# A change to a kernel

A Trainium2 kernel in raw Bass. Each change is traced through the code before it is run; then its result is given, and at the end why.

## The inputs

From the reference program:

~~~python
kernel_name = 'mk_gps_d2_gnn_r8_13fd0c'
~~~

The reference program's inputs, by name, type and shape:

~~~text
x: float32 [1250, 512]
src: int32 [21250]
dst: int32 [21250]
edge_attr_8: float32 [21250, 8]
L0_gnn_Wq: float32 [512, 512]
L0_gnn_bq: float32 [512]
L0_gnn_Wk: float32 [512, 512]
L0_gnn_bk: float32 [512]
L0_gnn_Wv: float32 [512, 512]
L0_gnn_bv: float32 [512]
L0_gnn_Wo: float32 [512, 512]
L0_gnn_bo: float32 [512]
L0_gnn_ln_att_g: float32 [512]
L0_gnn_ln_att_b: float32 [512]
L0_gnn_ln_ff_g: float32 [512]
L0_gnn_ln_ff_b: float32 [512]
L0_gnn_W1: float32 [1024, 512]
L0_gnn_b1: float32 [1024]
L0_gnn_W2: float32 [512, 1024]
L0_gnn_b2: float32 [512]
L0_mix_Wq: float32 [512, 512]
L0_mix_Wk: float32 [512, 512]
L0_mix_Wv: float32 [512, 512]
L0_mix_W1: float32 [512, 512]
L0_mix_W2: float32 [512, 512]
L0_ffn_W_f: float32 [1024, 512]
L0_ffn_b_f: float32 [512]
L0_ffn_W_i: float32 [1024, 512]
L0_ffn_b_i: float32 [512]
L0_ffn_W_c: float32 [1024, 512]
L0_ffn_b_c: float32 [512]
L0_ffn_W_o: float32 [1024, 512]
L0_ffn_b_o: float32 [512]
L1_gnn_W1: float32 [512, 256]
L1_gnn_b1: float32 [256]
L1_gnn_W2: float32 [256, 512]
L1_gnn_b2: float32 [512]
L1_mix_Wq: float32 [512, 512]
L1_mix_bq: float32 [512]
L1_mix_Wk: float32 [512, 512]
L1_mix_bk: float32 [512]
L1_mix_Wv: float32 [512, 512]
L1_mix_bv: float32 [512]
L1_mix_Wo: float32 [512, 512]
L1_mix_bo: float32 [512]
L1_ffn_Wr0: float32 [512, 4]
L1_ffn_W1_0: float32 [4, 512, 256]
L1_ffn_b1_0: float32 [4, 256]
L1_ffn_W2_0: float32 [4, 256, 512]
L1_ffn_b2_0: float32 [4, 512]
L1_ffn_Wr1: float32 [512, 8]
L1_ffn_W1_1: float32 [8, 512, 256]
L1_ffn_b1_1: float32 [8, 256]
L1_ffn_W2_1: float32 [8, 256, 512]
L1_ffn_b2_1: float32 [8, 512]
~~~

## The kernel

This version passes the check below. Parts that the changes do not touch are left out, as marked.

~~~python
from contextlib import ExitStack, contextmanager
import numpy as np
import concourse.bass as bass
from concourse import mybir
F32 = mybir.dt.float32
F16 = mybir.dt.float16
BF16 = mybir.dt.bfloat16
I32 = mybir.dt.int32
ALU = mybir.AluOpType
ACT = mybir.ActivationFunctionType
AX = mybir.AxisListType
RMAX = bass.bass_isa.ReduceOp.max
P = 128
N = 1250
E = 21250
C = 512
KC = C // P
RT = -(-N // P)
NP = RT * P
LAST = N - (RT - 1) * P
# ... lines 21 to 35 left out
    def semaphore(self, name):
        handle = self.nc.alloc_semaphore(name=name)
        self.used.append(handle)
        yield handle
# ... lines 40 to 107 left out
def transposes(g, name, blocks, dst_of, dtype=F32, per_bank=4, by="vector"):
# ... lines 109 to 112 left out
    with ExitStack() as ctx:
# ... lines 114 to 125 left out
        def copy_out(eng):
            for j, batch in enumerate(batches):
# ... lines 128 to 131 left out
                else:
                    ins = eng.activation(dst_of(j, len(batch)), src, ACT.Copy)
# ... lines 134 to 168 left out
def layer_norm(g, name, src, dst, gain=None, shift=None, loads=(), sq=None):
    nc = g.nc
    with ExitStack() as ctx:
# ... lines 172 to 200 left out
        def _(dve):
            for c, (a, w) in enumerate(COLS):
                dve.wait_ge(s_mean, c + 1)
                dve.tensor_tensor(dst[:, :, a:a + w], src[:, :, a:a + w],
                                  mean[c][:, 0:w].unsqueeze(1).broadcast_to([P, KC, w]),
                                  ALU.subtract).then_inc(s_centred, 1)
# ... lines 207 to 209 left out
            for c, (a, w) in enumerate(COLS):
# ... lines 211 to 213 left out
                dve.tensor_tensor(dst[:, :, a:a + w], dst[:, :, a:a + w],
                                  rstd[:, a:a + w].unsqueeze(1).broadcast_to([P, KC, w]),
                                  ALU.mult).then_inc(s_scaled, 1)
        @block.scalar
        def _(act):
# ... lines 219 to 224 left out
            if gain is not None:
                act.wait_ge(s_scaled, len(COLS))
                for k in range(KC):
                    act.activation(dst[:, k, :], dst[:, k, :], ACT.Identity, scale=gain[:, k:k + 1],
# ... lines 229 to 240 left out
def where(n):
    m, c = divmod(n, len(COLS))
    return m, slice(COLS[c][0], COLS[c][0] + COLS[c][1])
# ... lines 244 to 286 left out
def sort_edges(g, src_d, dst_d, attr_d, src_by_tile_d, table, tile_node):
    nc = g.nc
    with ExitStack() as ctx:
        def sb(name, shape, dt=F32):
            return ctx.enter_context(nc.sbuf_tensor(name, shape, dt))
        src_i = sb("src_i", [P, ET], I32)
        part_i = sb("part_i", [P, 2, ET], I32)
# ... lines 294 to 298 left out
        dst_i = sb("dst_i", [P, ET], I32)
# ... lines 300 to 308 left out
        tiles_i = sb("tiles_i", [P, RT], I32)
# ... lines 310 to 313 left out
        before = sb("before", [P, RT])
        start_i = sb("start_i", [P, 2, RT * ET], I32)
# ... lines 316 to 321 left out
        pos_i = sb("pos_i", [P, ET], I32)
        KT = 21
        keys = sb("keys", [P, 2, KT * P], I32)
        blank = sb("blank", [P, ST, FIELDS])
        with g.semaphore("edges_in") as edges_in, nc.Block() as block:
# ... lines 327 to 332 left out
            def _(dve):
# ... lines 334 to 340 left out
                dve.tensor_copy(edge[:, :, 1].bitcast(I32), src_i[:, :])
                dve.tensor_copy(edge[:, :, 2].bitcast(I32), dst_i[:, :])
# ... lines 343 to 351 left out
            def _(pool):
                pool.memset(blank[:, :, 0:1], 255.0)
                pool.memset(blank[:, :, 1:2].bitcast(I32), NP - 1)
# ... lines 355 to 386 left out
        with ExitStack() as inner:
# ... lines 388 to 396 left out
            def _(dve):
                dve.wait_ge(summed, 1)
                steps = [
# ... lines 400 to 405 left out
                    lambda: dve.tensor_tensor(first_tile[:, :], tiles_end[:, :], tiles[:, :], ALU.subtract),
                    lambda: dve.scalar_tensor_tensor(base[:, :], first_tile[:, :], float(P), bank[:, 1, 0:RT],
                                                     ALU.mult, ALU.add),
                    lambda: dve.tensor_tensor(before[:, :], run[:, :, ET - 1], total[:, :], ALU.subtract),
                    lambda: dve.tensor_tensor(base[:, :], base[:, :], before[:, :], ALU.subtract),
                    lambda: dve.tensor_tensor(run[:, :, :], run[:, :, :], count[:, :, :], ALU.subtract),
# ... lines 412 to 434 left out
        with ExitStack() as inner:
# ... lines 436 to 458 left out
            def _(dve):
                for b in range(banks_n):
                    n = min(per_bank, ET - b * per_bank)
                    ts = slice(b * per_bank, b * per_bank + n)
                    dve.wait_ge(found, b + 1)
                    dve.tensor_tensor(picked[:, ts, :, :],
                                      bank[b][:, 0:n * 2 * RT].rearrange("p (t a h) -> p t a h", a=2, h=RT),
                                      is_hi[:, ts, :].unsqueeze(2).broadcast_to([P, n, 2, RT]), ALU.mult)
                g.link(dve, dve.memset(rank[:, :], 0.0))
                for i, (a, n) in enumerate(chunks):
                    dve.wait_ge(keyed[i % 2], 16 * (i // 2 + 1))
                    for t in range(a, a + n):
                        ins = dve.scalar_tensor_tensor(same[:, :], keys[:, i % 2, (t - a) * P:(t - a + 1) * P],
                                                       src_f[:, t:t + 1], g.above[:, :], ALU.is_equal, ALU.mult,
# ... lines 473 to 477 left out
                g.link(dve, dve.scalar_tensor_tensor(pos[:, :], digits[:, :, 0], float(P), digits[:, :, 1],
                                                     ALU.mult, ALU.add))
                g.link(dve, dve.tensor_tensor(pos[:, :], pos[:, :], rank[:, :], ALU.add))
                dve.tensor_copy(pos_i[:, :], pos[:, :])
        with g.semaphore("scattered") as scattered, nc.Block() as block:
            @block.gpsimd
            def _(pool):
                for t in range(ET):
                    pool.indirect_dma_start(
                        table, bass.IndirectOffsetOnAxis(ap=pos_i[:, t:t + 1], axis=0),
# ... lines 488 to 492 left out
def edge_scores(g, sorted_e, q_table, k_table, score):
    nc = g.nc
    R = 4
    with ExitStack() as ctx:
        idx = ctx.enter_context(nc.sbuf_tensor("score_idx", [P, R, 2], I32))
# ... lines 498 to 506 left out
        def _(pool):
            with pool.Fori(0, ST - R + 1, R) as t0:
                for i in range(R):
                    t = t0 + i
                    wait_apart(pool, passed, free, t + 1)
                    pool.tensor_copy(idx[:, i, :], sorted_e[:, bass.ds(t, 1), 1:3].bitcast(I32)
                                     .rearrange("p a f -> p (a f)")).then_inc(indexed, 1)
                    wait_apart(pool, passed, indexed, t + 1)
                    for rows, table, f in ((q_rows, q_table, 0), (k_rows, k_table, 1)):
                        pool.indirect_dma_start(rows[:, i, :], None, table,
                                                bass.IndirectOffsetOnAxis(ap=idx[:, i, f:f + 1], axis=0)
                                                ).then_inc(gathered[i], 16)
        @block.vector
        def _(dve):
            for i in range(R):
                dve.memset(q_rows[:, i, 0:1], 0.0).then_inc(free, 1)
            with dve.Fori(0, ST - R + 1, R) as t0:
                for i in range(R):
                    t = t0 + i
                    dve.wait_ge(gathered[i], t0 * (32 // R) + 32)
                    dve.tensor_tensor(q_rows[:, i, :], q_rows[:, i, :], k_rows[:, i, :],
                                      ALU.mult).then_inc(multiplied, 1)
                    dve.wait_ge(multiplied, t + 1)
                    dve.tensor_reduce(score[:, bass.ds(t, 1), :].rearrange("p a h -> p (a h)"),
# ... lines 531 to 537 left out
        def sb(name, shape):
            return ctx.enter_context(nc.sbuf_tensor(f"{tag}_{name}", shape, F32))
# ... lines 540 to 577 left out
def segment_softmax_weights(g, sorted_e, score, table, p_table):
    nc = g.nc
    with ExitStack() as ctx:
        def sb(name, shape, dt=F32):
            return ctx.enter_context(nc.sbuf_tensor(name, shape, dt))
        key = sb("key", [P, ST + 2])
        edge_key_i = sb("edge_key_i", [P, 2], I32)
# ... lines 585 to 606 left out
        on_vector(g, [
            lambda dve: dve.tensor_copy(key[:, 1:ST + 1], sorted_e[:, :, 1].bitcast(I32)),
# ... lines 609 to 612 left out
            lambda dve: dve.tensor_scalar(start_f[:, :], start_f[:, :], -BIG, None, ALU.mult),
            lambda dve: dve.tensor_scalar(start_b[:, :], start_b[:, :], -BIG, None, ALU.mult),
            lambda dve: dve.scalar_tensor_tensor(s_f[:, :, :], score[:, :, :].rearrange("p t h -> p h t"),
                                                 float(D) ** -0.5,
                                                 sorted_e[:, :, 3:3 + H].rearrange("p t h -> p h t"),
                                                 ALU.mult, ALU.add),
# ... lines 619 to 622 left out
        on_vector(g, [
            lambda dve: dve.tensor_tensor(peak_f[:, :, :], peak_f[:, :, :], peak_b[:, :, ::-1], ALU.max),
            lambda dve: dve.tensor_tensor(s_f[:, :, :], s_f[:, :, :], peak_f[:, :, :], ALU.subtract),
# ... lines 626 to 637 left out
def aggregate(g, name, lo, dst, tile_node, rows_table, width, weight, acc):
    nc = g.nc
    R = 4
    extra = H if weight is not None else 1
    W = width + extra
    with ExitStack() as ctx:
        def sb(n, shape, dt=F32):
            return ctx.enter_context(nc.sbuf_tensor(f"{name}_{n}", shape, dt))
        def sem(n):
            return ctx.enter_context(g.semaphore(f"{name}_{n}"))
        idx = sb("idx", [P, R], I32)
# ... lines 649 to 656 left out
        def _(pool):
            with pool.Fori(0, ST - R + 1, R) as t0:
                for i in range(R):
                    t = t0 + i
                    wait_apart(pool, passed, free, t + 1)
                    pool.tensor_copy(idx[:, i:i + 1], dst[:, bass.ds(t, 1)]).then_inc(indexed, 1)
                    wait_apart(pool, passed, indexed, t + 1)
                    pool.indirect_dma_start(rows[:, i, 0:width], None, rows_table,
                                            bass.IndirectOffsetOnAxis(ap=idx[:, i:i + 1], axis=0)
                                            ).then_inc(gathered[i], 16)
        @block.vector
        def _(dve):
# ... lines 669 to 671 left out
            def prepare(t0, i):
# ... lines 673 to 675 left out
                else:
                    dve.wait_ge(gathered[i], t0 * (16 // R) + 16)
                    w_t = weight[:, bass.ds(t, 1), :].rearrange("p a h -> p (a h)")
                    dve.tensor_tensor(rows[:, i, 0:width].rearrange("p (h d) -> p h d", h=H),
                                      rows[:, i, 0:width].rearrange("p (h d) -> p h d", h=H),
                                      w_t.unsqueeze(2).broadcast_to([P, H, D]), ALU.mult)
                    dve.tensor_copy(rows[:, i, width:], w_t)
                dve.tensor_scalar(onehot[:, i, :], g.numbers_f[:, :], lo[:, bass.ds(t, 1)], None,
                                  ALU.is_equal).then_inc(ready, 1)
            def add(t0, i):
                t = t0 + i
                node = dve.value_load(tile_node[0:1, bass.ds(t, 1)], min_val=0, max_val=RT - 1)
                dve.wait_ge(summed, t + 1)
                dve.wait_ge(free, t + R)
                at = acc[:, bass.ds(node * W, W)]
# ... lines 691 to 708 left out
def kernel_body(nc, d, out):
    g = Ctx(nc)
    with ExitStack() as life:
        def sb(name, shape, dt=F32, scope=life):
            return scope.enter_context(nc.sbuf_tensor(name, shape, dt))
# ... lines 714 to 722 left out
        g.numbers = sb("numbers", [P, P], I32)
        g.numbers_f = sb("numbers_f", [P, P])
        g.sel = sb("sel", [8, 8, P])
        tile_node = sb("tile_node", [1, ST], I32)
        lo_t = sb("lo_t", [P, ST])
        dst_t = sb("dst_t", [P, ST], I32)
# ... lines 729 to 735 left out
        with ExitStack() as s0:
            tile_f = sb("tile_f", [1, ST], scope=s0)
            g.tile_numbers = sb("tile_numbers", [1, ST], scope=s0)
            tile_i = sb("tile_i", [1, ST], I32, scope=s0)
# ... lines 740 to 770 left out
        with ExitStack() as s0:
# ... lines 772 to 775 left out
            on_vector(g, [lambda dve: dve.tensor_copy(lo_t[:, :], by_tile[:, :, 0]),
                          lambda dve: dve.tensor_copy(dst_t[:, :], by_tile[:, :, 2].bitcast(I32))])
            aggregate(g, "attend", lo_t, dst_t, tile_node, v_table, C, weight, agg)
        with ExitStack() as s0:
# ... lines 780 to 793 left out
            gate = sb("gate", [P, 2, 512], scope=s0)
# ... lines 795 to 797 left out
            on_vector(g, [
# ... lines 799 to 801 left out
                lambda dve, r=r: dve.tensor_tensor(
                    acc[:, r, 0:C].rearrange("p (h e) -> p h e", h=H),
                    acc[:, r, 0:C].rearrange("p (h e) -> p h e", h=H),
                    denom[:, r, :].unsqueeze(2).broadcast_to([P, H, D]), ALU.mult) for r in range(RT)])
# ... lines 806 to 814 left out
            with ExitStack() as s1:
# ... lines 816 to 831 left out
                def _(act):
                    for n in range(len(groups)):
# ... lines 834 to 838 left out
                        act.activation(gate[:, n % 2, 0:w], banks[n % 4][:, 0:w], ACT.Sigmoid,
                                       bias=b1[:, m:m + 1]).then_inc(gated, 1)
                @block.vector
                def _(dve):
                    for n in range(len(groups)):
                        m, cs = where(n)
                        w = cs.stop - cs.start
                        dve.wait_ge(gated, n + 1)
                        dve.scalar_tensor_tensor(hid[:, m, cs], banks[n % 4][:, 0:w], b1[:, m:m + 1],
                                                 gate[:, n % 2, 0:w], ALU.add, ALU.mult).then_inc(emptied, 1)
            def add_ff(dve, n, bank):
                m, cs = where(n)
                return dve.scalar_tensor_tensor(x2[:, m, cs], bank, b2[:, m:m + 1], x2[:, m, cs], ALU.add, ALU.add)
            products(g, "ff2", linear(w2, hid, C, HID // P), add_ff)
            on_vector(g, [lambda dve: dve.tensor_tensor(x[:, :, :], x[:, :, :], x2[:, :, :], ALU.add)])
        att.close()
        g.end_phase()
        linear_attention_0(g, d, x, xn)
        g.end_phase()
        lstm(g, d, x, xn)
        g.end_phase()
        layer_1(g, d, x, xn, lo_t, dst_t, tile_node, r_table)
        with g.semaphore("result_out") as done, nc.Block() as block:
            @block.sync
            def _(sp):
                sp.dma_start(out, x[:, :, :].rearrange("p k n -> p (k n)")).then_inc(done, 16)
                sp.wait_ge(done, 16)
def linear_attention_0(g, d, x, xn):
    nc = g.nc
    with ExitStack() as s0:
        def sb(name, shape, dt=F32, scope=s0):
            return scope.enter_context(nc.sbuf_tensor(name, shape, dt))
        wa = sb("m_wa", [P, KC, C])
        wb = sb("m_wb", [P, KC, C])
        wc = sb("m_wc", [P, KC, C])
        rows = sb("m_rows", [P, RT, C])
        feat = sb("m_feat", [P, KC, NP])
        v = sb("m_v", [P, RT, C])
        qt = sb("m_qt", [P, KC, NP])
        context = sb("m_context", [P, KC, C])
        small = sb("m_small", [P, 3, RT])
        kmax = sb("m_kmax", [P, KC])
        ksum = sb("m_ksum", [P, KC])
        flat = lambda w: w[:, :, :].rearrange("p k n -> p (k n)")
        transfer(g, "m_w", [(flat(wa), d["m_Wq"]), (flat(wb), d["m_Wk"]), (flat(wc), d["m_Wv"])])
        products(g, "m_q", rows_of(wa, xn), lambda e, n, bank: e.activation(rows[:, n, :], bank, ACT.Copy),
                 by="scalar")
        products(g, "m_k", linear(wb, xn),
                 lambda e, n, bank: e.activation(feat[:, where(n)[0], where(n)[1]], bank, ACT.Copy),
                 by="scalar", loads=[(flat(wa), d["m_W1"])])
        products(g, "m_v", rows_of(wc, xn), lambda e, n, bank: e.activation(v[:, n, :], bank, ACT.Copy),
                 by="scalar", loads=[(flat(wb), d["m_W2"])])
        on_vector(g, [
            lambda dve: dve.tensor_reduce(small[:, 0, :], rows[:, :, :], AX.X, ALU.max, negate=True),
            lambda dve: dve.tensor_reduce(kmax[:, :], feat[:, :, 0:N], AX.X, ALU.max, negate=True),
            lambda dve: dve.memset(small[:, 1, :], 0.0)])
        on_scalar(g, "m_exp", [
            lambda act, r=r: act.activation(rows[:, r, :], rows[:, r, :], ACT.Exp, bias=small[:, 0, r:r + 1],
                                            accum_out=small[:, 1, r:r + 1]) for r in range(RT)] + [
            lambda act, k=k: act.activation(feat[:, k, 0:N], feat[:, k, 0:N], ACT.Exp, bias=kmax[:, k:k + 1],
                                            accum_out=ksum[:, k:k + 1]) for k in range(KC)])
        on_vector(g, [
            lambda dve: dve.memset(feat[:, :, N:], 0.0),
            lambda dve: dve.reciprocal(ksum[:, :], ksum[:, :]),
            lambda dve: dve.reciprocal(small[:, 2, :], small[:, 1, :])] + [
            lambda dve, r=r: dve.tensor_scalar(rows[:, r, :], rows[:, r, :], small[:, 2, r:r + 1],
                                               float(C) ** -0.5, ALU.mult, ALU.mult) for r in range(RT)])
        transposes(g, "m_q_turn", [rows[:, r, k * P:(k + 1) * P] for r in range(RT) for k in range(KC)],
                   lambda j, n: qt[:, :, j * P:(j + 1) * P], per_bank=KC)
        transposes(g, "m_k_turn", [feat[:, k, r * P:(r + 1) * P] for r in range(RT) for k in range(KC)],
                   lambda j, n: rows[:, j, :].rearrange("p (k n) -> p k n", k=KC), per_bank=KC)
        products(g, "m_context",
                 [[(rows[:, r, k * P:(k + 1) * P], v[:, r, :]) for r in range(RT)] for k in range(KC)],
                 lambda e, n, bank: e.tensor_scalar(context[:, n, :], bank, ksum[:, n:n + 1], None, ALU.mult))
        y, u = v[:, :, :].rearrange("p r c -> p (r c)").rearrange("p (k n) -> p k n", k=KC), feat
        def residual(dve, n, bank):
            m, cs = where(n)
            return dve.tensor_tensor(y[:, m, cs], bank, xn[:, m, cs], ALU.add)
        products(g, "m_attn", linear(context, qt), residual)
        products(g, "m_w1", linear(wa, y),
                 lambda e, n, bank: e.tensor_copy(u[:, where(n)[0], where(n)[1]], bank))
        def add_out(dve, n, bank):
            m, cs = where(n)
            return dve.tensor_tensor(x[:, m, cs], bank, x[:, m, cs], ALU.add)
        products(g, "m_w2", linear(wb, u), add_out)
# ... lines 924 to 930 stand in the diff
    with ExitStack() as s0:
        def sb(name, shape, dt=F32, scope=s0):
# ... lines 933 to 940 stand in the diff
            bits = sb("l_bits", [P, 1], I32, scope=s1)
            expo = sb("l_expo", [P, 1], scope=s1)
            squares = xp[:, :, :].rearrange("p n m -> p (n m)")[:, 0:KC * NP].rearrange("p (k n) -> p k n", k=KC)
            layer_norm(g, "l_ln", x, h, sq=squares,
                       loads=[(wh[:, :, :, :].rearrange("p k m n -> p (k m n)"), d["l_Wh"])])
            on_vector(g, [
                lambda dve: dve.tensor_reduce(top[:, 0:1], wh[:, :, :, :].rearrange("p k m n -> p (k m n)"), AX.X,
                                              ALU.max, apply_absolute_value=True),
                lambda dve: dve.tensor_scalar(top[:, 0:1], top[:, 0:1], 2.0 ** -20, None, ALU.max)])
            with nc.Block() as block:
                @block.gpsimd
                def _(pool):
                    pool.partition_all_reduce(top[:, 1:2], top[:, 0:1], P, RMAX)
            on_vector(g, [
                lambda dve: dve.tensor_scalar(bits[:, :], top[:, 1:2].bitcast(I32), 23, None,
# ... lines 956 to 970 stand in the diff
                    for gate in range(GATES):
                        v = wh[:, k, :, :].rearrange("p a n -> p (a n)").rearrange(
                            "p (a q r) -> p a q r", q=GATES, r=32)[:, :, gate, :]
                        o = w16[:, :, k, :, :].rearrange("p a j (b q r) -> p a (j b) q r", q=GATES,
                                                         r=32)[:, :, :, gate, :]
                        s = scale[:, 0:1] if gate < 3 else scale[:, 1:2]
                        if part == 0:
                            parts.append(lambda dve, o=o, v=v, s=s: dve.tensor_scalar(
                                o[:, 0], v, s, None, ALU.mult))
                        else:
                            parts.append(lambda dve, o=o, v=v, s=s: dve.scalar_tensor_tensor(
                                o[:, 1], v, s, o[:, 0], ALU.mult, ALU.subtract))
            on_vector(g, parts)
        with ExitStack() as s1:
            wx = sb("l_wx", [P, KC, GATES * C], scope=s1)
            bias = sb("l_bias", [P, M16], scope=s1)
            transfer(g, "l_wx_in", [(wx[:, :, :].rearrange("p k n -> p (k n)"), d["l_Wx"]), (bias[:, :], d["l_b"])])
            groups = [[(wx[:, k, gate * C + j * P:gate * C + (j + 1) * P], h[:, k, a:a + n]) for k in range(KC)]
# ... lines 989 to 995 stand in the diff
        turn = sb("l_turn", [P, 2, 2, 8, SLOT])
        z = sb("l_z", [P, 2, 8])
        th = sb("l_th", [P, 2, 8])
        gi = sb("l_gi", [P, KC])
        gf = sb("l_gf", [P, KC])
# ... lines 1001 to 1012 stand in the diff
        @block.tensor
        def _(pe):
            def rows(par, q, k, first=False, signal=None):
                for part in range(2):
                    for j in range(4):
                        mm = pe.matmul(banks[par][q][32 * j:32 * j + 2, 0:256], hp[:, par, k, :],
                                       w16[:, part, k, j, 256 * q:256 * q + 256],
                                       start=first and part == 0, stop=k == KC - 1 and part == 1)
                if signal is not None:
                    mm.then_inc(signal, 1)
            def step(t, par):
                pe.wait_ge(s_h[0], t + 1)
                rows(par, 0, 0, first=True)
                rows(par, 0, 1)
                rows(par, 1, 0, first=True)
                pe.wait_ge(s_h[1], t + 1)
                rows(par, 0, 2)
                rows(par, 0, 3, signal=s_gates[0])
                rows(par, 1, 1)
                rows(par, 1, 2)
                rows(par, 1, 3, signal=s_gates[1])
            with pe.Fori(0, N, 2) as t:
                step(t, 0)
                step(t + 1, 1)
        @block.scalar
        def _(act):
            act.preload_act_table(ACT.Tanh)
            def lay_input(t, par):
                act.activation(turn[:, par, :, :, 0],
                               xp[:, bass.ds(t, 1), :].rearrange("p a (q m) -> p (a q) m", q=2),
                               ACT.Copy).then_inc(s_input, 1)
# ... lines 1044 to 1054 stand in the diff
                step(t, 0)
                step(t + 1, 1)
        @block.vector
        def _(dve):
            for par in range(2):
                for q in range(2):
                    dve.memset(banks[par][q][:, :], 0.0)
            g.link(dve, dve.memset(c[:, :], 0.0))
            dve.memset(turn[:, :, :, :, :], 0.0).then_inc(s_clean, 1)
            dve.memset(hp[:, 0, 0:2, :], 0.0).then_inc(s_h[0], 1)
            dve.memset(hp[:, 0, 2:4, :], 0.0).then_inc(s_h[1], 1)
            def to_columns(t, par, q):
                dve.wait_ge(s_gates[q], t + 1)
                dve.transpose(turn[:, par, q, :, 1:33],
                              banks[par][q][:, 0:256].rearrange("p (m r) -> p m r", r=32)).then_inc(s_turned[q], 1)
# ... lines 1070 to 1111 stand in the diff
    W = 257
    with ExitStack() as s0:
        def sb(name, shape, dt=F32, scope=s0):
            return scope.enter_context(nc.sbuf_tensor(name, shape, dt))
        w1 = sb("c_w1", [P, KC, 256])
        b1 = sb("c_b1", [P, 256])
        w2 = sb("c_w2", [P, 2, C])
        b2 = sb("c_b2", [1, C])
        r = sb("c_r", [P, RT, 256])
        rt = sb("c_rt", [P, 2, NP])
        edges_t = sb("c_edges_t", [1, NP])
        layer_norm(g, "ln1", x, xn, loads=[(flat(w1), d["c_W1"]), (b1[:, :], d["c_b1"].partition_broadcast(P)),
                                           (flat(w2), d["c_W2"]), (b2[:, :], d["c_b2"])])
        tables(g, "r", xn, [w1], [b1[:, :]], [r_table], relu=True)
        acc = sb("c_acc", [P, RT * W])[:, :]
        aggregate(g, "conv", lo_t, dst_t, tile_node, r_table, 256, None, acc)
        transfer(g, "r_in", [(r[:, :, :], r_table.rearrange("(r p) f -> p r f", p=P))])
        a3 = acc.rearrange("p (r w) -> p r w", w=W)
        on_vector(g, [lambda dve: dve.tensor_tensor(r[:, :, :], r[:, :, :], a3[:, :, 0:256], ALU.add),
                      lambda dve: dve.tensor_scalar(a3[:, :, 256:257], a3[:, :, 256:257], 1.0, None, ALU.add)])
        transposes(g, "c_turn", [r[:, i, k * P:(k + 1) * P] for i in range(RT) for k in range(2)],
                   lambda j, n: rt[:, :, j * P:(j + 1) * P], per_bank=2)
        transposes(g, "c_edges_turn", [a3[:, i, 256:257] for i in range(RT)],
                   lambda j, n: edges_t[:, j * 4 * P:(j * 4 + n) * P].rearrange("p (n m) -> p n m", m=P))
        groups = [[(w2[:, k, m * P:(m + 1) * P], rt[:, k, a:a + n]) for k in range(2)]
                  + [(b2[:, m * P:(m + 1) * P], edges_t[:, a:a + n])] for m in range(KC) for a, n in COLS]
        def add(dve, n, bank):
            m, cs = where(n)
            return dve.tensor_tensor(x[:, m, cs], bank, x[:, m, cs], ALU.add)
        products(g, "c_w2_gemm", groups, add)
    g.end_phase()
    with ExitStack() as s0:
        def sb(name, shape, dt=F32, scope=s0):
            return scope.enter_context(nc.sbuf_tensor(name, shape, dt))
        wq, wk, wv, wo = [sb(f"a_w{n}", [P, KC, C]) for n in "qkvo"]
        bk, bv = sb("a_bk", [P, C]), sb("a_bv", [P, C])
        bq, bo = sb("a_bq", [P, KC]), sb("a_bo", [P, KC])
        q, q_low = sb("a_q", [P, KC, NP]), sb("a_q_low", [P, KC, NP])
        k, k_low = sb("a_k", [P, RT, C]), sb("a_k_low", [P, RT, C])
        v = sb("a_v", [P, RT, C])
        kv, ks = sb("a_kv", [P, KC, P]), sb("a_ks", [P, KC, P])
        o, inv = q_low, xn
        transfer(g, "a_w", [(flat(w), d[f"a_W{n}"]) for w, n in ((wq, "q"), (wk, "k"), (wv, "v"), (wo, "o"))]
                 + [(bk[:, :], d["a_bk"].partition_broadcast(P)), (bv[:, :], d["a_bv"].partition_broadcast(P)),
                    (bq[:, :], d["a_bq"]), (bo[:, :], d["a_bo"])])
        def q_parts(dve, n, bank):
            m, cs = where(n)
            dve.tensor_scalar(q_low[:, m, cs], bank, bq[:, m:m + 1], 0.0, ALU.add, ALU.min)
            return dve.tensor_scalar(q[:, m, cs], bank, bq[:, m:m + 1], 0.0, ALU.add, ALU.max)
        products(g, "a_q_gemm", linear(wq, xn), q_parts)
        products(g, "a_k_gemm", rows_of(wk, xn),
                 lambda e, n, bank: e.tensor_tensor(k[:, n, :], bank, bk[:, :], ALU.add))
        products(g, "a_v_gemm", rows_of(wv, xn),
                 lambda e, n, bank: e.tensor_tensor(v[:, n, :], bank, bv[:, :], ALU.add))
        on_vector(g, [lambda dve: dve.tensor_scalar(k_low[:, :, :], k[:, :, :], 0.0, None, ALU.min),
                      lambda dve: dve.tensor_scalar(k[:, :, :], k[:, :, :], 0.0, None, ALU.max)])
        on_scalar(g, "a_exp", [lambda act: act.activation(k_low[:, :, :], k_low[:, :, :], ACT.Exp),
                               lambda act: act.activation(q_low[:, :, :], q_low[:, :, :], ACT.Exp)])
        on_vector(g, [lambda dve: dve.tensor_tensor(k[:, :, :], k[:, :, :], k_low[:, :, :], ALU.add),
                      lambda dve: dve.tensor_tensor(q[:, :, :], q[:, :, :], q_low[:, :, :], ALU.add),
                      lambda dve: dve.memset(kv[:, :, :], 0.0), lambda dve: dve.memset(ks[:, :, :], 0.0)])
        true = [P] * (RT - 1) + [LAST]
        pairs = [[(k[0:n, i, j * P:(j + 1) * P], v[0:n, i, j * P:(j + 1) * P]) for i, n in enumerate(true)]
                 for j in range(KC)]
        sums = [[(k[0:n, i, j * P:(j + 1) * P], g.ones[0:n, :]) for i, n in enumerate(true)] for j in range(KC)]
        def diagonal(dve, n, bank):
            dst = (kv if n < KC else ks)[:, n % KC, :]
            dve.tensor_copy(dst[0:D, 0:D], bank[0:D, 0:D])
            return dve.tensor_copy(dst[D:P, D:P], bank[D:P, D:P])
        products(g, "a_kv_gemm", pairs + sums, diagonal)
        over = [[(kv[:, j, :], q[:, j, a:a + n])] for j in range(KC) for a, n in COLS]
        under = [[(ks[:, j, :], q[:, j, a:a + n])] for j in range(KC) for a, n in COLS]
        products(g, "a_under", under,
                 lambda e, n, bank: e.tensor_scalar(inv[:, where(n)[0], where(n)[1]], bank, 1e-6, None, ALU.add))
        on_vector(g, [lambda dve: dve.reciprocal(inv[:, :, :], inv[:, :, :])])
        products(g, "a_over", over,
                 lambda e, n, bank: e.tensor_tensor(o[:, where(n)[0], where(n)[1]], bank,
                                                    inv[:, where(n)[0], where(n)[1]], ALU.mult))
        def add_o(dve, n, bank):
            m, cs = where(n)
# ... lines 1192 to 1200 left out
def experts(g, d, level, n_e, src, dst):
    nc = g.nc
    F = 256 // P
    with ExitStack() as s0:
        def sb(name, shape, dt=F32):
            return s0.enter_context(nc.sbuf_tensor(f"e{level}_{name}", shape, dt))
# ... lines 1207 to 1220 left out
        on_vector(g, [
            lambda dve: dve.tensor_reduce(one[:, :], prob[:, :, :], AX.X, ALU.max),
            lambda dve: dve.tensor_tensor(prob[:, :, :], prob[:, :, :], wide(one[:, :]), ALU.subtract)])
        on_scalar(g, f"e{level}_exp", [lambda act: act.activation(prob[:, :, :], prob[:, :, :], ACT.Exp)])
        def greatest(first):
            return [
                lambda dve: dve.tensor_reduce(one[:, :], left[:, :, :], AX.X, ALU.max),
                lambda dve: dve.tensor_tensor(eq[:, :, :], left[:, :, :], wide(one[:, :]), ALU.is_equal),
                lambda dve: dve.tensor_tensor(eq[:, :, :], eq[:, :, :],
                                              prio[:, :].unsqueeze(1).broadcast_to([P, RT, n_e]), ALU.mult),
                lambda dve: dve.tensor_reduce(one[:, :], eq[:, :, :], AX.X, ALU.max),
                lambda dve: dve.tensor_tensor(eq[:, :, :], eq[:, :, :], wide(one[:, :]), ALU.is_equal),
                lambda dve: dve.scalar_tensor_tensor(left[:, :, :], eq[:, :, :], -2.0, left[:, :, :],
                                                     ALU.mult, ALU.add),
                (lambda dve: dve.tensor_copy(mask[:, :, :], eq[:, :, :])) if first else
                (lambda dve: dve.tensor_tensor(mask[:, :, :], mask[:, :, :], eq[:, :, :], ALU.add))]
        on_vector(g, [
            lambda dve: dve.tensor_reduce(one[:, :], prob[:, :, :], AX.X, ALU.add),
            lambda dve: dve.reciprocal(one[:, :], one[:, :]),
            lambda dve: dve.tensor_tensor(prob[:, :, :], prob[:, :, :], wide(one[:, :]), ALU.mult),
            lambda dve: dve.tensor_copy(left[:, :, :], prob[:, :, :]),
            lambda dve: dve.tensor_scalar(prio[:, :], g.numbers_f[:, 0:n_e], -1.0, float(n_e), ALU.mult, ALU.add),
# ... lines 1243 to 1291 left out
        def _(act):
            for n, (a, w, e) in enumerate(turns):
# ... lines 1294 to 1296 left out
                act.activation(p_all[:, n % 2, 0:w], spread[0][:, 0:w], ACT.Copy)
                act.activation(m_all[:, n % 2, 0:w], spread[1][:, 0:w], ACT.Copy).then_inc(sem["copied"], 1)
# ... lines 1299 to 1304 left out
        def _(dve):
            for n, (a, w, e) in enumerate(turns):
                dve.wait_ge(sem["copied"], n + 1)
                dve.wait_ge(sem["hidden"], n + 1)
                for f in range(F):
                    ins = dve.tensor_tensor(masked[:, n % 2, f, 0:w], h_bank[f][:, 0:w], m_all[:, n % 2, 0:w],
                                            ALU.mult)
# ... lines 1312 to 1315 left out
                for f in range(F):
                    ins = dve.tensor_tensor(hid[:, n % 2, f, 0:w], masked[:, n % 2, f, 0:w],
                                            p_all[:, n % 2, 0:w], ALU.mult)
# ... lines 1319 to 1324 left out
def kernel(**inputs):
# ... lines 1326 to 1335 left out
    x[:N] = a["x"]
    src = np.full(EP, NP - 1, np.int32)
# ... lines 1338 to 1380 left out
    return np.ascontiguousarray(r.reshape(P, KC, NP).transpose(1, 0, 2).reshape(C, NP).T[:N])
~~~

## The check

Each version is built for the chip and then run in the instruction-level simulator with its race detector on. The run must end, and the outputs must be finite and agree with the reference within bounds. A version can fail by a data race, a semaphore race, a deadlock, NaN or inf, wrong values, a read of memory that it has not written, or a refusal by the build. The simulator fills memory that was never written with NaN and refuses most reads of bytes that still belong to an earlier tile.

## Change 1, to the kernel above

~~~diff
--- before.py
+++ after.py
@@ -924,7 +924,7 @@
         on_vector(g, [lambda dve: dve.tensor_tensor(x[:, :, :], x[:, :, :], y, ALU.add)])
 GATES = 4
 M16 = KC * GATES
-H_SCALE = 2.0 ** 13
+Z_BITS = 20
 SLOT = 33
 def lstm(g, d, x, h):
     nc = g.nc
@@ -933,8 +933,8 @@
             return scope.enter_context(nc.sbuf_tensor(name, shape, dt))
         xp = sb("l_xp", [P, NP, M16])
         w16 = sb("l_w16", [P, 2, KC, 4, 512], F16)
-        scale = sb("l_scale", [P, 3])
-        scale_x = sb("l_scale_x", [P, 2])
+        scale = sb("l_scale", [P, 2])
+        h_scale = sb("l_h_scale", [P, 2])
         with ExitStack() as s1:
             wh = sb("l_wh", [P, KC, M16, P], scope=s1)
             top = sb("l_top", [P, 2], scope=s1)
@@ -956,15 +956,19 @@
                                               ALU.logical_shift_right),
                 lambda dve: dve.tensor_copy(expo[:, :], bits[:, :]),
                 lambda dve: dve.tensor_scalar(expo[:, :], expo[:, :], -1.0, 127.0 + 127 + 13, ALU.mult, ALU.add),
+                lambda dve: dve.tensor_scalar(expo[:, :], expo[:, :], 127.0 + Z_BITS - 15, None, ALU.max),
                 lambda dve: dve.tensor_copy(bits[:, :], expo[:, :]),
                 lambda dve: dve.tensor_scalar(scale[:, 1:2].bitcast(I32), bits[:, :], 23, None,
                                               ALU.logical_shift_left),
                 lambda dve: dve.tensor_scalar(scale[:, 0:1], scale[:, 1:2], 0.5, None, ALU.mult),
-                lambda dve: dve.tensor_scalar(expo[:, :], expo[:, :], -1.0, 127.0 + 127 - 13, ALU.mult, ALU.add),
+                lambda dve: dve.tensor_scalar(expo[:, :], expo[:, :], -Z_BITS, None, ALU.add),
                 lambda dve: dve.tensor_copy(bits[:, :], expo[:, :]),
-                lambda dve: dve.tensor_scalar(scale[:, 2:3].bitcast(I32), bits[:, :], 23, None,
+                lambda dve: dve.tensor_scalar(h_scale[:, 1:2].bitcast(I32), bits[:, :], 23, None,
                                               ALU.logical_shift_left),
-                lambda dve: dve.tensor_scalar(scale_x[:, :], scale[:, 0:2], H_SCALE, None, ALU.mult)])
+                lambda dve: dve.tensor_scalar(expo[:, :], expo[:, :], -1.0, 127.0 + 127 - 1, ALU.mult, ALU.add),
+                lambda dve: dve.tensor_copy(bits[:, :], expo[:, :]),
+                lambda dve: dve.tensor_scalar(h_scale[:, 0:1].bitcast(I32), bits[:, :], 23, None,
+                                              ALU.logical_shift_left)])
             parts = []
             for part in range(2):
                 for k in range(KC):
@@ -989,7 +993,7 @@
                       for j in range(KC) for gate in range(GATES) for a, n in COLS]
             def scaled(dve, n, bank):
                 m, cs = where(n)
-                s = scale_x[:, 0:1] if m % GATES < 3 else scale_x[:, 1:2]
+                s = 2.0 ** (Z_BITS - 1) if m % GATES < 3 else 2.0 ** Z_BITS
                 return dve.tensor_scalar(xp[:, cs, m], bank, bias[:, m:m + 1], s, ALU.add, ALU.mult)
             products(g, "l_xproj", groups, scaled)
         hp = sb("l_hp", [P, 2, KC, 2], F16)
@@ -1001,12 +1005,14 @@
         go = sb("l_go", [P, KC])
         c = sb("l_c", [P, KC])
         tc = sb("l_tc", [P, KC])
+        full = sb("l_full", [P, 2, KC])
         banks = [[s0.enter_context(nc.psum_tensor(f"l_bank{i}{q}", [P, 512], F32)) for q in range(2)]
                  for i in range(2)]
         def pair(name):
             return [s0.enter_context(g.semaphore(f"l_{name}{q}")) for q in range(2)]
         s_gates, s_turned, s_sum, s_tanh, s_terms, s_cell, s_tcell, s_full, s_h = [
             pair(n) for n in ("gates", "turned", "sum", "tanh", "terms", "cell", "tcell", "full", "h")]
+        s_kept = s0.enter_context(g.semaphore("l_kept"))
         s_input = s0.enter_context(g.semaphore("l_input"))
         s_clean = s0.enter_context(g.semaphore("l_clean"))
         block = s0.enter_context(nc.Block(no_gpsimd_drain=True))
@@ -1044,11 +1050,14 @@
             def step(t, par):
                 for q in range(2):
                     act.wait_ge(s_sum[q], t + 1)
-                    act.activation(th[:, q, :], z[:, q, :], ACT.Tanh, scale=scale[:, 2:3]).then_inc(s_tanh[q], 1)
+                    act.activation(th[:, q, :], z[:, q, :], ACT.Tanh, scale=2.0 ** -Z_BITS).then_inc(s_tanh[q], 1)
                     act.wait_ge(s_cell[q], t + 1)
                     act.activation(tc[:, 2 * q:2 * q + 2], c[:, 2 * q:2 * q + 2], ACT.Tanh,
                                    scale=0.5).then_inc(s_tcell[q], 1)
                 lay_input(t + 1, 1 - par)
+                act.wait_ge(s_full[1], t + 1)
+                act.activation(h[:, :, bass.ds(t, 1)].rearrange("p j a -> p (j a)"), full[:, par, :],
+                               ACT.Copy).then_inc(s_kept, 1)
             act.wait_ge(s_clean, 1)
             lay_input(0, 0)
             with act.Fori(0, N, 2) as t:
@@ -1070,42 +1079,46 @@
             def add_up(t, par, q):
                 dve.wait_ge(s_turned[q], t + 1)
                 dve.tensor_reduce(z[:, q, :], turn[:, par, q, :, 0:3], AX.X, ALU.add).then_inc(s_sum[q], 1)
-            def cell(t, q):
+            def cell_terms(t, q):
                 two = slice(2 * q, 2 * q + 2)
                 gate = th[:, q, :].rearrange("p (j q) -> p j q", q=GATES)
                 dve.wait_ge(s_tanh[q], t + 1)
                 dve.scalar_tensor_tensor(gi[:, two], gate[:, :, 1], 1.0, gate[:, :, 3], ALU.add, ALU.mult)
                 dve.scalar_tensor_tensor(gf[:, two], gate[:, :, 0], 1.0, c[:, two], ALU.add,
                                          ALU.mult).then_inc(s_terms[q], 1)
-                dve.tensor_scalar(go[:, two], gate[:, :, 2], H_SCALE / 2, H_SCALE / 2, ALU.mult, ALU.add)
+            def cell_sum(t, q):
+                two = slice(2 * q, 2 * q + 2)
+                gate = th[:, q, :].rearrange("p (j q) -> p j q", q=GATES)
                 dve.wait_ge(s_terms[q], t + 1)
                 dve.scalar_tensor_tensor(c[:, two], gf[:, two], 0.5, gi[:, two], ALU.mult,
                                          ALU.add).then_inc(s_cell[q], 1)
+                dve.tensor_scalar(go[:, two], gate[:, :, 2], h_scale[:, 0:1], h_scale[:, 0:1], ALU.mult, ALU.add)
             def hidden(t, par, q):
                 two = slice(2 * q, 2 * q + 2)
                 dve.wait_ge(s_tcell[q], t + 1)
-                dve.tensor_tensor(hp[:, 1 - par, two, 0], go[:, two], tc[:, two], ALU.mult)
-                dve.tensor_tensor(h[:, two, bass.ds(t, 1)].rearrange("p j a -> p (j a)"), go[:, two],
-                                  tc[:, two], ALU.mult).then_inc(s_full[q], 1)
+                dve.tensor_tensor(full[:, par, two], go[:, two], tc[:, two], ALU.mult)
+                dve.tensor_tensor(hp[:, 1 - par, two, 0], go[:, two], tc[:, two], ALU.mult).then_inc(s_full[q], 1)
                 dve.wait_ge(s_full[q], t + 1)
-                dve.tensor_tensor(hp[:, 1 - par, two, 1],
-                                  h[:, two, bass.ds(t, 1)].rearrange("p j a -> p (j a)"),
-                                  hp[:, 1 - par, two, 0], ALU.subtract).then_inc(s_h[q], 1)
+                dve.tensor_tensor(hp[:, 1 - par, two, 1], full[:, par, two], hp[:, 1 - par, two, 0],
+                                  ALU.subtract).then_inc(s_h[q], 1)
             def step(t, par):
                 dve.wait_ge(s_input, t + 1)
                 to_columns(t, par, 0)
                 add_up(t, par, 0)
                 to_columns(t, par, 1)
-                cell(t, 0)
+                cell_terms(t, 0)
                 add_up(t, par, 1)
+                cell_sum(t, 0)
                 hidden(t, par, 0)
-                cell(t, 1)
+                cell_terms(t, 1)
+                cell_sum(t, 1)
                 hidden(t, par, 1)
             with dve.Fori(0, N, 2) as t:
                 step(t, 0)
                 step(t + 1, 1)
             dve.wait_ge(s_h[1], N + 1)
-            dve.scalar_tensor_tensor(x[:, :, 0:N], h[:, :, 0:N], 1.0 / H_SCALE, x[:, :, 0:N], ALU.mult, ALU.add)
+            dve.wait_ge(s_kept, N)
+            dve.scalar_tensor_tensor(x[:, :, 0:N], h[:, :, 0:N], h_scale[:, 1:2], x[:, :, 0:N], ALU.mult, ALU.add)
 def layer_1(g, d, x, xn, lo_t, dst_t, tile_node, r_table):
     nc = g.nc
     flat = lambda w: w[:, :, :].rearrange("p k n -> p (k n)")
~~~

### Trace

**Step 1, the hunks in order.**
- `H_SCALE` goes and `Z_BITS = 20` comes.
- `scale` shrinks to [P,2], `scale_x` goes, and `h_scale` [P,2] comes in the LSTM scope.
- The exponent chain gains a clamp and now fills `h_scale[:, 1:2]` and `h_scale[:, 0:1]`.
- `scaled` uses immediates 2^19 and 2^20 for `xp`.
- `full` [P,2,KC] F32 and semaphore `s_kept` are added.
- ACT `step`: the tanh scale becomes an immediate. A wait on `s_full[1]` and a Copy from `full` to `h` are added, incrementing `s_kept`.
- DVE: `cell` is split into `cell_terms` and `cell_sum`, and the `go` instruction moves after the `c` instruction. `hidden` writes `full` and `hp`. The step order changes, and the tail waits for `s_kept`.

**Step 2, the scales.** Take a largest weight with exponent e = -3, so biased 124. `expo` = 267 - 124 = 143, and the clamp at 132 leaves it. `scale[:, 1:2]` = 2^16 and `scale[:, 0:1]` = 2^15. Then `expo` = 123, so `h_scale[:, 1:2]` = 2^-4. Next, 253 - 123 = 130 gives `h_scale[:, 0:1]` = 2^3. `go` = 8(1 + th) = 16·sigmoid, so the stored hidden value is 16·h. The final multiply by 2^-4 undoes it. The recurrent sum carries 2^16 · 2^4 = 2^20 for gate 3 and 2^19 for the others. This matches `scaled`, and `2.0 ** -Z_BITS` undoes it.

**Step 3, fp16 range.** Could `hp` overflow? `expo` is at least 132, so `scale[:, 1:2]` is at least 2^5 and the hidden scale at most 2^15. With |h| below 1 that stays under the fp16 maximum. At the example's scale of 16, a low part near 2^-14 is worth about 2^-18 in h, so precision is adequate.

**Step 4, operand legality.** `-Z_BITS` is a Python integer on an F32 operand. The Trainium skill, in its page on DVE scalar operands and state, states that an instruction immediate is fp32, so -20 is representable. The two pointer scalars of `go` are both `h_scale[:, 0:1]`, one dtype. `h_scale` is written in the chain before the block starts. The helper body of `on_vector` is left out; the chain keeps the form it had.

**Step 5, `full` from DVE to ACT.** ACT does `act.wait_ge(s_full[1], t + 1)` and reads all four columns of `full[:, par, :]`. DVE writes `full[:, par, 0:2]`, later `full[:, par, 2:4]`, then `hp` with `.then_inc(s_full[q], 1)`. The increment sits on the instruction after the write. The same form appears for `gi`, whose write is followed by `gf` carrying `s_terms[q]`. DVE is a strict FIFO, and the increment comes from a later engine instruction at its completion, so both halves are covered at t = 0, 600 and 1249.

**Step 6, reuse of `full`.** Can DVE at t = 2 overwrite `full[:, 0, :]` while ACT still copies t = 0? ACT's Copy of t = 0 precedes its tanh of t = 1 in the ACT FIFO. DVE passes `s_tanh[0] >= 2` in step 1 before it reaches step 2. Two slots suffice.

**Step 7, `h` and the tail.** ACT writes columns 0 to 1249, one `s_kept` increment each, 1250 in all. `dve.wait_ge(s_kept, N)` with N = 1250 covers the last column before the final `scalar_tensor_tensor`.

**Step 8, deadlock.** At t = 0, DVE increments `s_sum[0]`, and ACT makes `s_tanh[0]` = 1, then waits for `s_cell[0]`. DVE does `cell_terms(0,0)`, `add_up(...,1)`, then `cell_sum`, which increments `s_cell[0]`. ACT produces `s_tcell[0]`, and `hidden` proceeds. The second half repeats this, with `s_sum[1]` already 1. ACT's new wait on `s_full[1]` comes after its last contribution to step 0. `to_columns` for q = 1 needs only PE progress gated by `s_h`, as already incremented. No cycle forms, and the last trip has the same shape.

**Step 9, `go`.** What orders its write before its read? In `cell_sum` the order is:
- `dve.scalar_tensor_tensor(c[:, two], ...).then_inc(s_cell[q], 1)`
- `dve.tensor_scalar(go[:, two], ...)`, with no increment.

`hidden(t, par, q)` follows directly:
- `dve.wait_ge(s_tcell[q], t + 1)`
- `dve.tensor_tensor(full[:, par, two], go[:, two], tc[:, two], ALU.mult)`.

At t = 0, q = 0, `s_tcell[0]` reaches 1 through ACT's tanh of `c`, released by `s_cell[0]` = 1. That increment belongs to the `c` instruction, issued before `go`. Nothing in this chain implies that `go` has completed. Formerly `go` stood before `c`, so the completion of `c` covered it.

**Step 10, does the DVE queue close it?** The Trainium skill, in its VectorE page, warns that the drain between DVE instructions is no visibility fence: a same-engine read after write with no semaphore measured stale, and a wait handled by the sequencer is not an intervening engine instruction. Between writing and reading `go` there is only such a wait, on an older event. The kernel itself puts a wait between dependent DVE instructions elsewhere: `s_terms` before `c`, `s_full` before the `hp` low part. The ACT round trip may make the values come out right in time, but no edge exists. The pair recurs for both q on every step.

**Step 11, other moved reads.** `go` reads `th` after `s_cell`. ACT rewrites `th[:, q]` only after `s_sum[q] >= t + 2`, from a later DVE instruction, so that order holds. The next write of `go` follows waits on later DVE increments such as `s_full[q]`, so it is ordered too.

**Step 12, weighing.** Scales, counts, slots and `s_kept` hold. The fault is the unordered write and read of `go[:, two]` on DVE, present on every schedule from the first step. A race detector should report it before any value comparison. The forecast is a data race.

Verdict before the run: it fails with a data race (chance of passing: 5 in 100).

### Result

The version failed with a data race.

~~~text
RaceCondition: Single-core race (core 0)
READ(l_go) without proper synchronization with prior op WRITE(l_go) which is DVE instruction #1686, but this READ is only synchronized with DVE instructions through #1685.
Prior Instruction I-5820 : DVE TensorScalarPtr out=[dt.float32@l_go_set:[[4, 128], [1, 2]]] in=[dt.float32@l_th_set+2:[[16, 128], [4, 2]], dt.float32@l_h_scale_set:[[2, 128], [1, 1]], dt.float32@l_h_scale_set:[[2, 128], [1, 1]]] op0=AluOpType.mult reverse0=False op1=AluOpType.add reverse1=False apply_transpose=False is_tensor_scalar_addr=False is_scalar_tensor_tensor=False is_tensor_tensor_scan=False negate_second_output=False 
Current Instruction I-5822 : DVE TensorTensor wait:S[l_tcell0]>=R[DVE_tmp_5804] out=[dt.float32@l_full_set:[[8, 128], [1, 2]]] in=[dt.float32@l_go_set:[[4, 128], [1, 2]], dt.float32@l_tc_set:[[4, 128], [1, 2]]] op=AluOpType.mult 
~~~

## Trying a fix

Step 9 found this: the prior instruction, I-5820 (DVE #1686), is the unsignalled `go` write in `cell_sum`. The reader, I-5822, writes `full`; its wait on `l_tcell0` reaches back only to #1685, the `c` instruction. A repair must signal and await `go` itself, leaving `c` first.

~~~diff
--- before.py
+++ after.py
@@ -1014,4 +1014,5 @@
             pair(n) for n in ("gates", "turned", "sum", "tanh", "terms", "cell", "tcell", "full", "h")]
         s_kept = s0.enter_context(g.semaphore("l_kept"))
+        s_out = pair("out")
         s_input = s0.enter_context(g.semaphore("l_input"))
         s_clean = s0.enter_context(g.semaphore("l_clean"))
@@ -1093,8 +1094,10 @@
                 dve.scalar_tensor_tensor(c[:, two], gf[:, two], 0.5, gi[:, two], ALU.mult,
                                          ALU.add).then_inc(s_cell[q], 1)
-                dve.tensor_scalar(go[:, two], gate[:, :, 2], h_scale[:, 0:1], h_scale[:, 0:1], ALU.mult, ALU.add)
+                dve.tensor_scalar(go[:, two], gate[:, :, 2], h_scale[:, 0:1], h_scale[:, 0:1], ALU.mult,
+                                  ALU.add).then_inc(s_out[q], 1)
             def hidden(t, par, q):
                 two = slice(2 * q, 2 * q + 2)
                 dve.wait_ge(s_tcell[q], t + 1)
+                dve.wait_ge(s_out[q], t + 1)
                 dve.tensor_tensor(full[:, par, two], go[:, two], tc[:, two], ALU.mult)
                 dve.tensor_tensor(hp[:, 1 - par, two, 0], go[:, two], tc[:, two], ALU.mult).then_inc(s_full[q], 1)
~~~

Each step increments `s_out[q]` once, on the `go` write, and `hidden` waits for `t + 1` before either read of `go`. The next increment follows that wait in DVE order, so the count cannot race or deadlock. Two more semaphores are taken, and the left-out semaphore helper likely retires them as it does the others. A second fault hidden so far, in the scales or in `full`, is the remaining risk; the orders checked for `full`, `hp` and `h` hold. Chance of passing: 88 in 100.

The patched version passed the check.

The pass confirms that `s_out[q]` supplies the missing order, and that no second fault shows; the patched version was not run on a chip. The patch cures the fault and keeps `c` ahead of `go`, for two more semaphores. The cause's "must signal and await `go` itself" is too strong: `go` placed before `c`, as formerly, is covered by `s_cell[q]`. The semaphore helper is not wholly left out: its printed part appends each handle to `self.used` and yields it. What retires the handles is left out, so that the new ones are retired was a guess.

## Why change 1 failed

The deciding rule behind the message: a wait on a compute instruction's increment proves that instruction, the compute instructions before it on that engine and what these had waited for, but no instruction issued after it.

On a chip the harm is unclear. The Trainium skill's VectorE page measured stale reads for consecutive instructions with no semaphore. Here an ACT round trip probably leaves `go` time to land, though nothing guarantees it.

The trace in hindsight. The forecast of a data race was right. Step 9 decided it, and step 10 rightly refused to let queue order close the gap.

Recounted for biased exponent 124: 267 - 124 = 143, 143 - 20 = 123 and 253 - 123 = 130, so the factors 2^16, 2^-4 and 2^3 in step 2 stand.

The patched version's pass supports, for the simulator and the inputs of the check, the scales, the two slots of `full`, the `s_kept` count and the absence of deadlock. It also supports step 11, because `go` still reads `th` after `c` is issued. Step 4 rested partly on the left-out body of `on_vector`.

To carry over. When an instruction without an increment is moved past the one whose increment covered it, follow the later reader's wait back, through any other engine, to the instruction on the writer's engine whose increment it rests on. That wait covers nothing issued on that engine after that instruction, even when the reader is on the same VectorE queue; a write issued later needs an order of its own, such as an increment of its own, or one on a compute instruction after it, that the reader's waits reach, or, when the reader is on the same queue, an explicit drain between the two.
